# Selective-scan output sum: pre-adding some state products on GpSimd before the TensorE accumulation, with the matching semaphore counts

A Trainium2 kernel in raw Bass, reviewed for correctness before it was run.

## The reference

~~~python
import numpy as np
import jax
import jax.numpy as jnp
def _softmax(x, axis=-1):
    return jax.nn.softmax(x, axis=axis)
def _gelu(x):
    return jax.nn.gelu(x, approximate=True)
def _silu(x):
    return jax.nn.silu(x)
def _sigmoid(x):
    return jax.nn.sigmoid(x)
def _layernorm(x, axis=-1, eps=1e-05):
    m = jnp.mean(x, axis=axis, keepdims=True)
    v = jnp.var(x, axis=axis, keepdims=True)
    return (x - m) / jnp.sqrt(v + eps)
def _scatter_add(tgt, idx, src, axis=0):
    return tgt.at[idx].add(src)
def _segment_sum(src, seg, n):
    return jax.ops.segment_sum(src, seg, n)
kernel_name = 'mk_lm_tower_d1_tok_ids768_r4_7f8bb7'
def setup_inputs(seed: int=0):
    np.random.seed(seed)
    _w = jnp.asarray
    def _rec_inputs():
        import jax
        import jax.numpy as jnp
        _rk = jax.random.key(seed)
        x = jax.random.randint(jax.random.fold_in(_rk, 1), (4, 1024), 0, 31983, jnp.int32)
        return x
    x = _rec_inputs()
    def _L0_tok_setup():
        import jax, jax.numpy as jnp
        import numpy as np
        NUM_EMBEDDINGS = 8000
        EMBED_DIM = 192
        BATCH, POS = (2, 512)
        INIT_RANGE = 0.02
        key = jax.random.key(seed)
        kx, kw = jax.random.split(key)
        x = jax.random.randint(kx, (BATCH, POS), 0, NUM_EMBEDDINGS, dtype=jnp.int64 if jax.config.jax_enable_x64 else jnp.int32)
        W = jax.random.normal(kw, (NUM_EMBEDDINGS, EMBED_DIM), dtype=jnp.float32) * INIT_RANGE
        return {'x': x, 'W': W}
    _L0_tok_all = _L0_tok_setup()
    _L0_tok_in = {k: v for k, v in _L0_tok_all.items() if k in ('W',)}
    del _L0_tok_all
    def _L0_attn_setup():
        import jax, jax.numpy as jnp
        import numpy as np
        D_MODEL = 192
        EXPAND = 2
        D_INNER = EXPAND * D_MODEL
        N_STATE = 16
        D_CONV = 4
        DT_RANK = 48
        B, L = (2, 512)
        def _layernorm(x, w, b, eps=1e-05):
            mu = jnp.mean(x, axis=-1, keepdims=True)
            var = jnp.mean(jnp.square(x - mu), axis=-1, keepdims=True)
            return (x - mu) * jax.lax.rsqrt(var + eps) * w + b
        def _selective_scan(u, delta, A, Bm, Cm, Dv):
            deltaA = jnp.exp(delta[..., None] * A)
            deltaB_u = delta[..., None] * Bm[:, :, None, :] * u[..., None]
            def step(h, t):
                dA_t, dBu_t, C_t = t
                h = dA_t * h + dBu_t
                y = jnp.einsum('bdn,bn->bd', h, C_t)
                return (h, y)
            h0 = jnp.zeros(u.shape[:1] + A.shape, u.dtype)
            _, ys = jax.lax.scan(step, h0, (deltaA.transpose(1, 0, 2, 3), deltaB_u.transpose(1, 0, 2, 3), Cm.transpose(1, 0, 2)))
            y = ys.transpose(1, 0, 2)
            return y + u * Dv
        key = jax.random.key(seed)
        ks = jax.random.split(key, 10)
        g = lambda k, shape, s=0.02: jax.random.normal(k, shape, dtype=jnp.float32) * s
        A_log = jnp.log(jnp.tile(jnp.arange(1, N_STATE + 1, dtype=jnp.float32), (D_INNER, 1)))
        return {'x': jax.random.normal(ks[0], (B, L, D_MODEL), dtype=jnp.float32), 'ln_w': jnp.ones((D_MODEL,), jnp.float32), 'ln_b': jnp.zeros((D_MODEL,), jnp.float32), 'in_proj_w': g(ks[1], (2 * D_INNER, D_MODEL)), 'conv_w': g(ks[2], (D_INNER, 1, D_CONV), 0.2), 'conv_b': jnp.zeros((D_INNER,), jnp.float32), 'x_proj_w': g(ks[3], (DT_RANK + 2 * N_STATE, D_INNER)), 'dt_proj_w': g(ks[4], (D_INNER, DT_RANK), 0.1), 'dt_proj_b': g(ks[5], (D_INNER,), 0.5), 'A_log': A_log, 'D_param': jnp.ones((D_INNER,), jnp.float32), 'out_proj_w': g(ks[6], (D_MODEL, D_INNER))}
    _L0_attn_all = _L0_attn_setup()
    _L0_attn_in = {k: v for k, v in _L0_attn_all.items() if k in ('ln_w', 'ln_b', 'in_proj_w', 'conv_w', 'conv_b', 'x_proj_w', 'dt_proj_w', 'dt_proj_b', 'A_log', 'D_param', 'out_proj_w')}
    del _L0_attn_all
    def _L0_ffn_setup():
        import jax, jax.numpy as jnp
        import numpy as np
        D_MODEL, D_FF, N_EXPERTS, TOP_K = (192, 768, 8, 2)
        B, S = (2, 256)
        LN_EPS = 1e-05
        def _layernorm(x, gamma, beta):
            mu = jnp.mean(x, axis=-1, keepdims=True)
            var = jnp.mean(jnp.square(x - mu), axis=-1, keepdims=True)
            return (x - mu) * jax.lax.rsqrt(var + LN_EPS) * gamma + beta
        key = jax.random.key(seed)
        k1, k2, k3, k4 = jax.random.split(key, 4)
        return {'hidden_states': jax.random.normal(k1, (B, S, D_MODEL), dtype=jnp.float32), 'ln_gamma': jnp.ones((D_MODEL,), dtype=jnp.float32), 'ln_beta': jnp.zeros((D_MODEL,), dtype=jnp.float32), 'router_w': jax.random.normal(k2, (D_MODEL, N_EXPERTS), dtype=jnp.float32) * 0.02, 'w1': jax.random.normal(k3, (N_EXPERTS, D_MODEL, D_FF), dtype=jnp.float32) * 0.02, 'w2': jax.random.normal(k4, (N_EXPERTS, D_FF, D_MODEL), dtype=jnp.float32) * 0.02}
    _L0_ffn_all = _L0_ffn_setup()
    _L0_ffn_in = {k: v for k, v in _L0_ffn_all.items() if k in ('ln_gamma', 'ln_beta', 'router_w', 'w1', 'w2')}
    del _L0_ffn_all
    return {'x': x, 'L0_tok_W': _L0_tok_in['W'], 'L0_attn_ln_w': _L0_attn_in['ln_w'], 'L0_attn_ln_b': _L0_attn_in['ln_b'], 'L0_attn_in_proj_w': _L0_attn_in['in_proj_w'], 'L0_attn_conv_w': _L0_attn_in['conv_w'], 'L0_attn_conv_b': _L0_attn_in['conv_b'], 'L0_attn_x_proj_w': _L0_attn_in['x_proj_w'], 'L0_attn_dt_proj_w': _L0_attn_in['dt_proj_w'], 'L0_attn_dt_proj_b': _L0_attn_in['dt_proj_b'], 'L0_attn_A_log': _L0_attn_in['A_log'], 'L0_attn_D_param': _L0_attn_in['D_param'], 'L0_attn_out_proj_w': _L0_attn_in['out_proj_w'], 'L0_ffn_ln_gamma': _L0_ffn_in['ln_gamma'], 'L0_ffn_ln_beta': _L0_ffn_in['ln_beta'], 'L0_ffn_router_w': _L0_ffn_in['router_w'], 'L0_ffn_w1': _L0_ffn_in['w1'], 'L0_ffn_w2': _L0_ffn_in['w2']}
def reference(x, L0_tok_W, L0_attn_ln_w, L0_attn_ln_b, L0_attn_in_proj_w, L0_attn_conv_w, L0_attn_conv_b, L0_attn_x_proj_w, L0_attn_dt_proj_w, L0_attn_dt_proj_b, L0_attn_A_log, L0_attn_D_param, L0_attn_out_proj_w, L0_ffn_ln_gamma, L0_ffn_ln_beta, L0_ffn_router_w, L0_ffn_w1, L0_ffn_w2):
    import jax
    import jax.numpy as jnp
    def _L0_tok_ref(x, W):
        import jax, jax.numpy as jnp
        import numpy as np
        NUM_EMBEDDINGS = 8000
        EMBED_DIM = 192
        BATCH, POS = (2, 512)
        INIT_RANGE = 0.02
        onehot = jax.nn.one_hot(x, NUM_EMBEDDINGS, dtype=W.dtype)
        return jnp.einsum('bpn,nd->bpd', onehot, W)
    def _L0_attn_ref(x, ln_w, ln_b, in_proj_w, conv_w, conv_b, x_proj_w, dt_proj_w, dt_proj_b, A_log, D_param, out_proj_w):
        import jax, jax.numpy as jnp
        import numpy as np
        D_MODEL = 192
        EXPAND = 2
        D_INNER = EXPAND * D_MODEL
        N_STATE = 16
        D_CONV = 4
        DT_RANK = 48
        B, L = (2, 512)
        def _layernorm(x, w, b, eps=1e-05):
            mu = jnp.mean(x, axis=-1, keepdims=True)
            var = jnp.mean(jnp.square(x - mu), axis=-1, keepdims=True)
            return (x - mu) * jax.lax.rsqrt(var + eps) * w + b
        def _selective_scan(u, delta, A, Bm, Cm, Dv):
            deltaA = jnp.exp(delta[..., None] * A)
            deltaB_u = delta[..., None] * Bm[:, :, None, :] * u[..., None]
            def step(h, t):
                dA_t, dBu_t, C_t = t
                h = dA_t * h + dBu_t
                y = jnp.einsum('bdn,bn->bd', h, C_t)
                return (h, y)
            h0 = jnp.zeros(u.shape[:1] + A.shape, u.dtype)
            _, ys = jax.lax.scan(step, h0, (deltaA.transpose(1, 0, 2, 3), deltaB_u.transpose(1, 0, 2, 3), Cm.transpose(1, 0, 2)))
            y = ys.transpose(1, 0, 2)
            return y + u * Dv
        xn = _layernorm(x, ln_w, ln_b)
        xr = xn @ in_proj_w.T
        xin, res = jnp.split(xr, 2, axis=-1)
        xc = xin.transpose(0, 2, 1)
        xc = jax.lax.conv_general_dilated(xc, conv_w, window_strides=(1,), padding=[(D_CONV - 1, 0)], dimension_numbers=('NCH', 'OIH', 'NCH'), feature_group_count=D_INNER)
        xc = xc + conv_b[None, :, None]
        xin = jax.nn.silu(xc.transpose(0, 2, 1))
        A = -jnp.exp(A_log)
        dbc = xin @ x_proj_w.T
        dt, Bm, Cm = jnp.split(dbc, [DT_RANK, DT_RANK + N_STATE], axis=-1)
        delta = jax.nn.softplus(dt @ dt_proj_w.T + dt_proj_b)
        y = _selective_scan(xin, delta, A, Bm, Cm, D_param)
        y = y * jax.nn.silu(res)
        return y @ out_proj_w.T
    def _L0_ffn_ref(hidden_states, ln_gamma, ln_beta, router_w, w1, w2):
        import jax, jax.numpy as jnp
        import numpy as np
        D_MODEL, D_FF, N_EXPERTS, TOP_K = (192, 768, 8, 2)
        B, S = (2, 256)
        LN_EPS = 1e-05
        def _layernorm(x, gamma, beta):
            mu = jnp.mean(x, axis=-1, keepdims=True)
            var = jnp.mean(jnp.square(x - mu), axis=-1, keepdims=True)
            return (x - mu) * jax.lax.rsqrt(var + LN_EPS) * gamma + beta
        Bz, Sz, D = hidden_states.shape
        residual = hidden_states
        x = _layernorm(hidden_states, ln_gamma, ln_beta)
        tokens = x.reshape(-1, D)
        T = tokens.shape[0]
        logits = tokens @ router_w
        probs = jax.nn.softmax(logits, axis=-1)
        topw, topi = jax.lax.top_k(probs, TOP_K)
        topw = topw / jnp.sum(topw, axis=-1, keepdims=True)
        gates = jnp.zeros((T, N_EXPERTS), dtype=tokens.dtype)
        gates = gates.at[jnp.arange(T)[:, None], topi].set(topw)
        h = jnp.einsum('td,edf->etf', tokens, w1)
        h = jax.nn.silu(h)
        y = jnp.einsum('etf,efd->etd', h, w2)
        out = jnp.einsum('te,etd->td', gates, y)
        return residual + out.reshape(Bz, Sz, D)
    h = _L0_tok_ref(x, L0_tok_W)
    h = h + _L0_attn_ref(_layernorm(h, axis=-1), L0_attn_ln_w, L0_attn_ln_b, L0_attn_in_proj_w, L0_attn_conv_w, L0_attn_conv_b, L0_attn_x_proj_w, L0_attn_dt_proj_w, L0_attn_dt_proj_b, L0_attn_A_log, L0_attn_D_param, L0_attn_out_proj_w)
    h = h + _L0_ffn_ref(_layernorm(h, axis=-1), L0_ffn_ln_gamma, L0_ffn_ln_beta, L0_ffn_router_w, L0_ffn_w1, L0_ffn_w2)
    return h
_drawn_inputs = setup_inputs
def setup_inputs(seed=0):
    import zlib
    import numpy as np
    out = dict(_drawn_inputs(seed))
    spreads = {'L0_attn_ln_w': (1.0, 0.2),
     'L0_attn_ln_b': (0.0, 0.1),
     'L0_attn_conv_b': (0.0, 0.1),
     'L0_attn_D_param': (1.0, 0.2),
     'L0_ffn_ln_gamma': (1.0, 0.2),
     'L0_ffn_ln_beta': (0.0, 0.312)}
    factors = {'L0_attn_x_proj_w': 8.0,
     'L0_attn_dt_proj_w': 8.0,
     'L0_attn_dt_proj_b': 8.0,
     'L0_attn_A_log': 8.0}
    for name, (base, spread) in spreads.items():
        noise = np.random.default_rng([zlib.crc32(name.encode()), seed]).standard_normal(out[name].shape)
        drawn = base * np.exp(spread * noise) if base else spread * noise
        out[name] = jnp.asarray(drawn.astype(out[name].dtype))
    for name, factor in factors.items():
        out[name] = (out[name] * factor).astype(out[name].dtype)
    return out
~~~

## The kernel before

This version passed the check below.

Parts that the change does not touch are left out, as marked.

~~~python
from contextlib import ExitStack
import numpy as np
import concourse.bass as bass
from concourse import mybir
F32 = mybir.dt.float32
BF16 = mybir.dt.bfloat16
U32 = mybir.dt.uint32
I32 = mybir.dt.int32
ALU = mybir.AluOpType
ACT = mybir.ActivationFunctionType
AX_X = mybir.AxisListType.X
P = 128
VOCAB = 8000
D = 192
DH = D - P
DI = 384
MT = DI // P
N = 16
TAPS = 4
R = 48
BATCH, SEQ = 4, 1024
TOK = BATCH * SEQ
CH = 512
TPC = CH // P
HALVES = SEQ // CH
NCH = TOK // CH
GT = TOK // P
DFF, E = 768, 8
FT = DFF // P
EPS = 1e-5
DT0, B0, C0, XR = 0, 64, 96, 112
CG = 2
ROW_ID, ROW_W, ROW_E, ROW = D, D + 1, D + 3, D + 5
TS = 256
TT = TS // P
LIST = TOK + TS
PAD_ROW = E * LIST
NT = 40
assert (2 * TOK + E * (TS - 1)) // TS < NT and NT % 4 == 0
HALO = TAPS - 1
HS = 4
AHEAD = 3
PAST = 0x7FFFFFFF
EXP_LN = "natural_log_exp_and_others"
ORDER = ["pre CONV2", "post OUT0", "post OUT1", "pre RES0", "pre XP", "pre RES1", "pre DT0", "pre DT1",
         "post TA", "post TB", "pre DT2", "pre RES2", "post LOGITS", "early TA", "early TB", "early IN0",
         "early IN1", "early IN2", "post RANKS", "early CONV0", "early CONV1"]
USES = len(ORDER)
EARLY = [x[6:] for x in ORDER if x.startswith("early ")]
PRE = [x[4:] for x in ORDER if x.startswith("pre ")]
POST = [x[5:] for x in ORDER if x.startswith("post ")]
assert len(ORDER) == len(EARLY) + len(PRE) + len(POST)
EMPTY = ("RANKS",)
FIRST_USE = len(POST) - len(EMPTY)
FIRST_SCAN = 2 * len(EARLY) + len(PRE)
def bank_of(b, i):
    return i % 2, b * USES + i // 2
def pre_use(b, r, what):
    k = 2 * b + r if isinstance(b, int) else 2
    if what in EARLY:
        if k == 0:
            return bank_of(0, FIRST_USE + EARLY.index(what))
        if k == 1:
            return bank_of(0, FIRST_USE + len(EARLY) + len(PRE) + EARLY.index(what))
        at = ORDER.index("early " + what)
        return bank_of(b, FIRST_SCAN + (r - 2) * USES + at)
    if k == 0:
        return bank_of(0, FIRST_USE + len(EARLY) + PRE.index(what))
    if k == 1:
        return bank_of(0, FIRST_USE + 2 * len(EARLY) + len(PRE) + PRE.index(what))
    return bank_of(b, FIRST_SCAN + (r - 1) * USES + ORDER.index("pre " + what))
def post_use(b, r, what):
    if isinstance(b, int) and 2 * b + r >= NCH - 2:
        return bank_of(0, FIRST_SCAN + (NCH - 1) * USES + (2 * b + r - NCH + 2) * len(POST) + POST.index(what))
    return bank_of(b, FIRST_SCAN + (r + 1) * USES + ORDER.index("post " + what))
def settle(eng, passed):
    eng.sem_inc(passed, 1)
def mamba_moe(nc, ids, emb, c128, ident_d, sel_d, before_d, w_in, w_x, w_dt, w_out, router_w, w1, w2,
              out, c_scratch, lists):
    with ExitStack() as ctx:
        def sb(name, shape, dt=F32, stack=ctx):
            return stack.enter_context(nc.sbuf_tensor(name, shape, dt))
        def ps(name, shape, stack=ctx):
            return stack.enter_context(nc.psum_tensor(name, shape, F32))
        def sem(name):
            return ctx.enter_context(nc.semaphore(name))
        ids_sb = sb("ids_sb", [P, GT], I32)
        h_all = sb("h_all", [P, GT + TPC, D])
        ident = sb("ident", [P, P])
        minus_half = sb("minus_half", [P, TPC])
        class Norm:
# ... lines 92 to 129 left out
        def layer_norm_stats(dve, w, src, k):
# ... lines 131 to 138 left out
            dve.wait_ge(w.aggr_done, k + 1)
            nc.vector.tensor_scalar(w.var_eps[:, :], w.mv[:, :, 1], EPS, None, ALU.add).then_inc(w.var_ready, 1)
        def layer_norm_power(pool, w, k):
            pool.wait_ge(w.var_ready, k + 1)
            nc.gpsimd.tensor_tensor(w.rstd[:, :], w.var_eps[:, :], minus_half[:, :], ALU.pow)\
                .then_inc(w.rstd_done, 1)
        def layer_norm_apply(dve, w, src, dst, k):
# ... lines 146 to 151 left out
        with ExitStack() as mctx:
# ... lines 153 to 177 left out
            hst = sb("hst", [P, 2, MT, CH], F32, mctx)
            hc = sb("hc", [P, HS, MT, CH], F32, mctx)
            h_last = sb("h_last", [P, MT, N], F32, mctx)
            yg = sp_one
# ... lines 182 to 203 left out
            fills = sb("fills", [P, E, TOK // TS], F32, mctx)
            tiles_of = sb("tiles_of", [P, E], F32, mctx)
            tile_end = sb("tile_end", [P, E], F32, mctx)
            fit = sb("fit", [P, NT, E], F32, mctx)
            row_f = sb("row_f", [P, NT], F32, mctx)
            idle = sb("idle", [P, NT], F32, mctx)
            run = sb("run", [P, GT + 1, E], F32, mctx)
            work = [ps(f"work{k}", [P, CH], mctx) for k in range(2)]
            b_bc = ps("b_bc", [P, CH], mctx)
            decay_ps = ps("decay_ps", [P, 2, CH], mctx)
            decay_sb = sb("decay_sb", [P, CH], F32, mctx)
            decay = [decay_ps[:, 0, :], decay_ps[:, 1, :], decay_sb[:, :]]
            y_ps = ps("y_ps", [P, MT, CH], mctx)
            filled = [sem(f"work_filled{k}") for k in range(2)]
            freed = [sem(f"work_freed{k}") for k in range(2)]
            diag_ready = sem("diag_ready")
            a_exp_done = sem("a_exp_done")
            a_ready = sem("a_ready")
            halo_ready = sem("halo_ready")
            silu_done = sem("silu_done")
            rows_ready = sem("rows_ready")
            split_step = sem("split_step")
            parts_ready = sem("parts_ready")
            c_stored = sem("c_stored")
            c_loaded = [sem(f"c_loaded{k}") for k in range(2)]
            abs_done = sem("abs_done")
            exp_done = sem("exp_done")
            one_done = sem("one_done")
            ln_done = sem("ln_done")
            sp_step = sem("sp_step")
            delta_ready = sem("delta_ready")
            du_ready = sem("du_ready")
            b_bc_ready = sem("b_bc_ready")
            dbu_ready = sem("dbu_ready")
            decay_ready = sem("decay_ready")
            scanned = sem("scanned")
            last_saved = sem("last_saved")
            hc_ready = sem("hc_ready")
            hc_added = sem("hc_added")
            gated = sem("gated")
            iota_ready = sem("iota_ready")
            start_ready = sem("start_ready")
            residual_added = sem("residual_added")
            stored = sem("stored")
            soft_step = sem("soft_step")
            prob_exp = sem("prob_exp")
            top_step = sem("top_step")
            pick_step = sem("pick_step")
            picked = sem("picked")
            slot_step = sem("slot_step")
            rank_step = sem("rank_step")
            slots_ready = sem("slots_ready")
            table_step = sem("table_step")
            block = mctx.enter_context(nc.Block())
            def no(b, r):
                return b * 2 + r
            @block.sync
            def _(sp):
                sp.dma_start(ids_sb[:, :], ids).then_inc(ids_in, 16)
                for dst, src in ((vec[:, :], c128), (ident[:, :], ident_d), (sel[:, :, :], sel_d),
                                 (w_in_a[:, :], w_in[0:P, :]), (w_in_b[:, :], w_in[P:D, :]),
                                 (w_x_sb[:, :, :], w_x.rearrange("(m p) r -> p m r", p=P)),
                                 (w_dt_sb[:, :], w_dt), (before[:, :], before_d),
                                 (router_a[:, :], router_w[0:P, :]), (router_b[:, :], router_w[P:D, :]),
                                 (w_out_sb[:, :, :], w_out.rearrange("(m p) r -> p m r", p=P))):
                    sp.dma_start(dst, src).then_inc(weights_in, 16)
                def spread_c(b, r, first=False):
                    c, s = no(b, r), r % 2
                    sp.wait_ge(rows_ready, 2 * c + 2)
                    sp.dma_start(c_scratch[s], c_rows[:, :]).then_inc(c_stored, 16)
                    sp.wait_ge(c_stored, 16 * c + 16)
                    settle(sp, passed)
                    for g in range(N // CG):
                        if not (first and g < 2):
                            sp.wait_ge(hc_ready, c * N + (g - 1) * CG + 2)
                            settle(sp, passed)
                        src = c_scratch[s:s + 1, g * CG:(g + 1) * CG, :].broadcast_to([P, CG, CH])
                        sp.dma_start(c_bc[:, g % 2, :, :], src).then_inc(c_loaded[g % 2], 16)
                def store_residual(b, r):
# ... lines 283 to 306 left out
                sp.wait_ge(padded, 16 * (E + 1))
            @block.gpsimd
            def _(pool):
                nc.gpsimd.memset(minus_half[:, :], -0.5).then_inc(half_ready, 1)
                nc.gpsimd.iota(expert_no[:, :], [[1, E]], base=0, channel_multiplier=0,
                               allow_small_or_imprecise_dtypes=True)
                nc.gpsimd.iota(list_start[:, :], [[LIST, E]], base=0, channel_multiplier=0,
                               allow_small_or_imprecise_dtypes=True)
                nc.gpsimd.iota(tile_no[:, :], [[TS, NT]], base=0, channel_multiplier=0,
                               allow_small_or_imprecise_dtypes=True)
                nc.gpsimd.iota(token_no[:, :], [[P, GT]], base=0, channel_multiplier=1).then_inc(iota_ready, 1)
                nc.gpsimd.memset(pad[:, :, :], 0.0).then_inc(pad_zero, 1)
                pool.wait_ge(pad_zero, 1)
                nc.gpsimd.iota(pad[:, :, ROW_ID:ROW_ID + 1].bitcast(I32), [[0, TT]], base=TOK, channel_multiplier=0)\
                    .then_inc(pad_ready, 1)
                pool.wait_ge(ids_in, 16)
                for g in range(GT):
                    if g in (0, TPC):
                        pool.wait_ge(h_zero, 1 if g == 0 else 2)
                    if g == 2 * TPC:
                        pool.wait_ge(half_ready, 1)
                    if g >= 2 * TPC and g % 2 == 0 and (g - 2 * TPC) // 2 < 4:
                        layer_norm_power(pool, pre_norm, (g - 2 * TPC) // 2)
                    nc.gpsimd.indirect_dma_start(
                        h_all[:, g, :], None, emb, bass.IndirectOffsetOnAxis(ids_sb[:, g:g + 1].bitcast(U32), 0),
                        bounds_check=VOCAB - 1, oob_is_err=False).then_inc(gathered[min(g // TPC, 2)], 16)
                def scatter(b, r, k):
                    s, choice, i = r % 2, k // TPC, k % TPC
                    nc.gpsimd.indirect_dma_start(
                        lists, bass.IndirectOffsetOnAxis(slot[:, s, choice, i:i + 1], 0), row[:, s, i, :], None,
                        bounds_check=E * LIST - 1, oob_is_err=False).then_inc(scattered[s], 16)
                def scan_chunk(b, r, first=False, last=False):
                    c, s = no(b, r), r % 2
                    for n in range(N):
                        q = c * N + n
                        if n == 0 and not first:
                            pool.wait_ge(slots_ready, c)
                        if n % CG == 0:
                            g = n // CG
                            pool.wait_ge(c_loaded[g % 2], 16 * (N // CG // 2 * c + g // 2 + 1))
                            settle(pool, passed)
                        pool.wait_ge(scanned, MT * (q + 2))
                        if s == 0:
                            settle(pool, passed)
                            nc.gpsimd.tensor_copy(h_last[:, :, n:n + 1], hst[:, n % 2, :, CH - 1:CH])\
                                .then_inc(last_saved, 1)
                        pool.wait_ge(hc_added, q + 1)
                        nc.gpsimd.tensor_tensor(hc[:, n % HS, :, :], hst[:, n % 2, :, :],
                                                c_bc[:, (n // CG) % 2, n % CG:n % CG + 1, :].broadcast_to([P, MT, CH]),
                                                ALU.mult).then_inc(hc_ready, 1)
                        if not last and n in (3, 6):
                            layer_norm_power(pool, pre_norm, 2 * (c + 2) + (n == 6))
                        if not first and n in (5, 7):
                            layer_norm_power(pool, post_norm, 2 * (c - 1) + (n == 7))
                        if not first and 6 <= n < 14:
                            scatter(b, r - 2, n - 6)
                scan_chunk(0, 0, first=True)
                with pool.Fori(0, BATCH - 1) as b:
                    scan_chunk(b, 1)
                    scan_chunk(b, 2)
                scan_chunk(BATCH - 1, 1, last=True)
                pool.wait_ge(slots_ready, NCH)
                for k in range(2 * TPC):
                    scatter(BATCH - 1, 0, k)
                for step in range(2):
                    layer_norm_power(pool, post_norm, 2 * (NCH - 1) + step)
                pool.wait_ge(slots_ready, NCH + 1)
                for k in range(2 * TPC):
                    scatter(BATCH - 1, 1, k)
                pool.wait_ge(scattered[0], 16 * 2 * TPC * BATCH)
                pool.wait_ge(scattered[1], 16 * 2 * TPC * (BATCH + 1))
            @block.scalar
            def _(act):
                act.wait_ge(weights_in, 16 * 11)
                nc.scalar.preload_act_table_set(EXP_LN)
                nc.scalar.activation(a_exp[:, :, :], a_log, ACT.Exp).then_inc(a_exp_done, 1)
                act.wait_ge(a_exp_done, 1)
                nc.scalar.mul(a_neg[:, :, :], a_exp[:, :, :], -1.0).then_inc(a_ready, 1)
                act.wait_ge(a_ready, 1)
                def evacuate(b, r, u, dst, r0=0, r1=P, **kw):
                    k, uses = pre_use(b, r, u)
                    act.wait_ge(filled[k], uses + 1)
                    func = ACT.Identity if kw else ACT.Copy
                    nc.scalar.activation(dst, work[k][r0:r1, :], func, **kw).then_inc(freed[k], 1)
                def post_norm_out(b, r):
                    for what, dst, r1, part in (("TA", xm_a, P, 0), ("TB", xm_b, DH, 1)):
                        k, uses = post_use(b, r, what)
                        act.wait_ge(filled[k], uses + 1)
                        nc.scalar.activation(dst[:, :], work[k][0:r1, :], ACT.Identity,
                                             scale=gamma[part], bias=beta[part]).then_inc(freed[k], 1)
# ... lines 397 to 418 left out
                def rows_out(b, r):
# ... lines 420 to 422 left out
                    nc.scalar.activation(b_rows[:, :], work[k][B0:B0 + N, :], ACT.Copy).then_inc(rows_ready, 1)
                    if not (isinstance(c, int) and c == 0):
                        act.wait_ge(c_stored, 16 * c)
                    nc.scalar.activation(c_rows[:, :], work[k][C0:C0 + N, :], ACT.Copy).then_inc(rows_ready, 1)
# ... lines 427 to 441 left out
                def softplus_ln(b, r):
                    act.wait_ge(sp_step, 2 * no(b, r) + 1)
                    nc.scalar.activation(sp_one[:, :, :], sp_one[:, :, :], ACT.Ln).then_inc(ln_done, 1)
                def scan_chunk(b, r, first=False, last=False):
                    c, s = no(b, r), r % 2
                    act.wait_ge(delta_ready, c + 1)
                    for n in range(N):
# ... lines 449 to 453 left out
                        if last and n == 3:
                            nc.scalar.activation(gres[:, s, :, :], gres[:, s, :, :], ACT.Silu).then_inc(silu_done, 1)
                            nc.scalar.preload_act_table_set(EXP_LN)
                        if not first and n == 10:
                            post_norm_out(b, r - 1)
                        if not first and n == 12:
                            router_exp(b, r - 1)
                        if n in (0, 1):
# ... lines 462 to 519 left out
                router_exp(BATCH - 1, 1)
            @block.tensor
            def _(pe):
                pe.wait_ge(weights_in, 16 * 11)
# ... lines 524 to 531 left out
                def turn(b, r, part):
# ... lines 533 to 536 left out
                    for i in range(TPC):
                        mm = nc.tensor.transpose(work[k][0:rows, i * P:(i + 1) * P],
                                                 x1[:, i, c0:c0 + rows], ident[:, :])
                    mm.then_inc(filled[k], 1)
                def project_in(b, r, u, m):
                    if u == "IN0":
                        moved(b, r, "TA")
                        moved(b, r, "TB")
                    k = claim(pre_use(b, r, u))
                    nc.tensor.matmul(work[k][:, :], w_in_a[:, m * P:(m + 1) * P], xn_a[:, :], start=True, stop=False)
                    nc.tensor.matmul(work[k][:, :], w_in_b[:, m * P:(m + 1) * P], xn_b[:, :], start=False, stop=True)\
                        .then_inc(filled[k], 1)
                def convolve(b, r, m):
                    moved(b, r, f"IN{m}")
                    k = claim(pre_use(b, r, f"CONV{m}"))
                    for tap in range(TAPS):
                        mm = nc.tensor.matmul(work[k][:, :], conv_diag[:, m, tap, :], xin[:, m, tap:tap + CH],
                                              start=(tap == 0), stop=(tap == TAPS - 1))
                    mm.then_inc(filled[k], 1)
                def project_x(b, r):
                    c = no(b, r)
                    pe.wait_ge(silu_done, 2 * c + 1)
                    k = claim(pre_use(b, r, "XP"))
                    for m in range(MT):
                        mm = nc.tensor.matmul(work[k][0:XR, :], w_x_sb[:, m, :], u_sb[:, r % 2, m, :],
                                              start=(m == 0), stop=(m == MT - 1))
                    mm.then_inc(filled[k], 1)
                def project_dt(b, r, m):
                    moved(b, r, "XP")
                    k = claim(pre_use(b, r, f"DT{m}"))
                    nc.tensor.matmul(work[k][:, :], w_dt_sb[:, m * P:(m + 1) * P], dt_sb[:, :],
                                     start=True, stop=True).then_inc(filled[k], 1)
                def post_turn(b, r):
                    pe.wait_ge(post_norm.norm_done, 2 * no(b, r) + 2)
                    for what, c0, rows in (("TA", 0, P), ("TB", P, DH)):
                        k = claim(post_use(b, r, what))
                        settle(pe, passed)
                        for i in range(TPC):
                            mm = nc.tensor.transpose(work[k][0:rows, i * P:(i + 1) * P],
                                                     row[:, r % 2, i, c0:c0 + rows], ident[:, :])
                        mm.then_inc(filled[k], 1)
                def route(b, r):
                    for what in ("TA", "TB"):
# ... lines 580 to 582 left out
                    for i in range(TPC):
                        for part, (xm, rt) in enumerate(((xm_a, router_a), (xm_b, router_b))):
                            mm = nc.tensor.matmul(work[k][:, i * E:(i + 1) * E], xm[:, i * P:(i + 1) * P], rt[:, :],
                                                  start=(part == 0), stop=(part == 1))
                    mm.then_inc(filled[k], 1)
                def rank(b, r):
                    pe.wait_ge(picked, no(b, r) + 1)
                    k = claim(post_use(b, r, "RANKS"))
                    both = pick[:, 2, :, :].rearrange("p i e -> p (i e)")
                    nc.tensor.matmul(work[k][:, 0:TPC * E], before[:, :], both, start=True, stop=True)
                    nc.tensor.matmul(work[k][:, TPC * E:2 * TPC * E], ones[:, :], both, start=True, stop=True)\
                        .then_inc(filled[k], 1)
                def project_out(b, r, pair):
                    pe.wait_ge(gated, no(b, r) + 1)
                    k = claim(post_use(b, r, f"OUT{pair}"))
                    for i in range(2):
                        t = (2 * pair + i) * P
                        for m in range(MT):
                            mm = nc.tensor.matmul(work[k][:, i * D:(i + 1) * D], yg[:, m, t:t + P],
                                                  w_out_sb[:, m, :], start=(m == 0), stop=(m == MT - 1))
                    mm.then_inc(filled[k], 1)
                def broadcast_b(b, r, n):
                    if n >= N:
                        r, n = r + 1, n - N
                    c = no(b, r)
                    if n == 0:
                        pe.wait_ge(parts_ready, c + 1)
                    pe.wait_ge(dbu_ready, c * N + n + 1)
                    nc.tensor.matmul(b_bc[:, :], sel[:, n, :], b_parts[:, r % 2, :], start=True, stop=True)\
                        .then_inc(b_bc_ready, 1)
                def skip(b, r):
                    c = no(b, r)
                    if not (isinstance(c, int) and c == 0):
                        pe.wait_ge(gated, c)
                    for m in range(MT):
                        nc.tensor.matmul(y_ps[:, m, :], d_diag[:, m, :], u_sb[:, r % 2, m, :], start=True, stop=False)
                def scan_chunk(b, r, first=False, last=False):
                    c = no(b, r)
                    if first:
                        for n in range(AHEAD):
                            broadcast_b(b, r, n)
                    for n in range(N):
                        if n == 0:
                            broadcast_b(b, r, AHEAD)
                            skip(b, r)
                        pe.wait_ge(hc_ready, c * N + n + 3)
                        for m in range(MT):
                            mm = nc.tensor.matmul(y_ps[:, m, :], ident[:, :], hc[:, n % HS, m, :],
                                                  start=False, stop=(n == N - 1))
                        mm.then_inc(hc_added, 1)
                        if n > 0 and not (last and n + AHEAD >= N):
                            broadcast_b(b, r, n + AHEAD)
                        if not first:
                            if n in (2, 3):
                                project_out(b, r - 1, n - 2)
                            if n == 8:
                                post_turn(b, r - 1)
                            if n == 10:
                                route(b, r - 1)
                        if not last:
                            if n == 1:
                                convolve(b, r + 1, 2)
                            if n == 4:
                                project_in(b, r + 1, "RES0", MT)
                            if n == 5:
                                project_x(b, r + 1)
                            if n == 6:
                                project_in(b, r + 1, "RES1", MT + 1)
                            if n == 7:
                                project_dt(b, r + 1, 0)
                                project_dt(b, r + 1, 1)
                            if n == 9:
                                project_dt(b, r + 1, 2)
                                project_in(b, r + 1, "RES2", MT + 2)
                            if n == 10:
                                turn(b, r + 2, 0)
                            if n == 11:
                                turn(b, r + 2, 1)
                            if n == 12:
                                project_in(b, r + 2, "IN0", 0)
                                project_in(b, r + 2, "IN1", 1)
                            if n == 13:
                                project_in(b, r + 2, "IN2", 2)
                        if n == 13:
                            if first:
                                k = claim(post_use(b, r - 1, "RANKS"))
                                pe.sem_inc(filled[k], 1)
                                pe.sem_inc(freed[k], 1)
                            else:
                                rank(b, r - 1)
                        if not last and n in (14, 15):
                            convolve(b, r + 2, n - 14)
                for part in range(2):
# ... lines 676 to 703 left out
            def _(dve):
# ... lines 705 to 713 left out
                nc.vector.memset(xin[:, :, 0:HALO], 0.0).then_inc(halo_ready, 1)
                for reads in (last_saved, hc_ready):
                    nc.vector.sem_inc(reads, 2)
                nc.vector.sem_inc(scanned, MT)
                nc.vector.sem_inc(hc_added, HS)
                nc.vector.sem_inc(dbu_ready, 1)
                for k in range(2):
                    had = len(range(k, FIRST_USE, 2))
                    nc.vector.sem_inc(filled[k], had)
                    nc.vector.sem_inc(freed[k], had + 1)
                dve.wait_ge(weights_in, 16 * 11)
                for m in range(MT):
                    for tap in range(TAPS):
                        nc.vector.tensor_scalar(conv_diag[:, m, tap, :], ident[:, :], conv_w[:, m, tap:tap + 1],
                                                None, ALU.mult)
                    last_diag = nc.vector.tensor_scalar(d_diag[:, m, :], ident[:, :], d_par[:, m, :], None, ALU.mult)
                last_diag.then_inc(diag_ready, 1)
                x1_tiles = [x1[:, i, :] for i in range(TPC)]
                def norm_source(b, r):
                    return [h_all[:, bass.ds((no(b, r)) * TPC + i, 1), :].rearrange("p a d -> p (a d)")
                            if not isinstance(b, int) else h_all[:, no(b, r) * TPC + i, :] for i in range(TPC)]
                def norm_stats(b, r, step):
                    layer_norm_stats(dve, pre_norm, norm_source(b, r) if step == 0 else x1_tiles, 2 * no(b, r) + step)
                def norm_apply(b, r, step):
                    if step == 0 and not (isinstance(b, int) and no(b, r) == 0):
                        pb, pr = (b, r - 1)
                        k, uses = pre_use(pb, pr, "TB")
                        dve.wait_ge(filled[k], uses + 1)
                    layer_norm_apply(dve, pre_norm, norm_source(b, r) if step == 0 else x1_tiles, x1_tiles,
                                     2 * no(b, r) + step)
                def next_halo(b, r):
# ... lines 745 to 796 left out
                def post_norm_mid(b, r):
# ... lines 798 to 800 left out
                    h = h_all[:, bass.ds(c * TPC, TPC), :]
                    nc.vector.tensor_tensor(h, h, x3[:, :, :], ALU.add).then_inc(residual_added, 1)
                    layer_norm_stats(dve, post_norm, x3_tiles, 2 * c + 1)
                def post_norm_last(b, r):
# ... lines 805 to 821 left out
                def choose(b, r):
                    c, s = no(b, r), r % 2
                    t = top_step
                    dve.wait_ge(prob_exp, c + 1)
                    nc.vector.tensor_reduce(col[:, 1, :], prob[:, 1, :, :], AX_X, ALU.add).then_inc(t, 1)
                    dve.wait_ge(t, 8 * c + 1)
                    nc.vector.reciprocal(col[:, 2, :], col[:, 1, :]).then_inc(t, 1)
# ... lines 829 to 841 left out
                    last.then_inc(t, 1)
                    nc.vector.tensor_tensor(col[:, 0, :], top[:, :, 0], top[:, :, 1], ALU.add).then_inc(t, 1)
                    dve.wait_ge(t, 8 * c + 6)
                    nc.vector.reciprocal(col[:, 1, :], col[:, 0, :]).then_inc(t, 1)
# ... lines 846 to 860 left out
                def find_slots(b, r):
# ... lines 862 to 864 left out
                    for i in range(TPC):
# ... lines 866 to 868 left out
                        nc.vector.tensor_tensor(run_next, run_now, work[k][:, (TPC + i) * E:(TPC + i + 1) * E],
                                                ALU.add).then_inc(rank_step, 1)
                        dve.wait_ge(rank_step, 6 * c + i + 1)
                    nc.vector.tensor_tensor(place[:, :, :], run[:, bass.ds(c * TPC, TPC), :],
                                            work[k][:, 0:TPC * E].rearrange("p (i e) -> p i e", e=E),
                                            ALU.add).then_inc(rank_step, 1)
                    dve.wait_ge(rank_step, 6 * c + 5)
                    settle(dve, freed[k])
# ... lines 877 to 879 left out
                    dve.wait_ge(rank_step, 6 * c + 6)
                    nc.vector.tensor_reduce(slot_f[:, :, :], placed[:, :, :, :], AX_X, ALU.add).then_inc(slot_step, 1)
                    dve.wait_ge(slot_step, c + 1)
                    nc.vector.tensor_copy(slot[:, s, :, :], slot_f[:, :, :]).then_inc(slots_ready, 1)
                def gate(b, r):
                    c = no(b, r)
                    dve.wait_ge(hc_added, (c + 1) * N + HS)
                    dve.wait_ge(silu_done, 2 * c + (2 if isinstance(c, int) and c == NCH - 1 else 3))
                    nc.vector.tensor_tensor(yg[:, :, :], y_ps[:, :, :], gres[:, r % 2, :, :], ALU.mult)\
                        .then_inc(gated, 1)
                def add_out(b, r, pair):
# ... lines 891 to 893 left out
                    nc.vector.tensor_tensor(h, h, work[k][:, 0:2 * D].rearrange("p (a d) -> p a d", a=2),
                                            ALU.add).then_inc(freed[k], 1)
                def scan_chunk(b, r, first=False, last=False):
                    c, s = no(b, r), r % 2
                    dve.wait_ge(du_ready, c + 1)
                    if s == 1:
                        dve.wait_ge(last_saved, (b + 1) * N + 2)
                    for n in range(N):
# ... lines 902 to 909 left out
                        dve.wait_ge(dbu_ready, q + 2)
                        dve.wait_ge(hc_ready, q + 1)
                        if s == 0:
                            dve.wait_ge(last_saved, (b + r // 2) * N + n + 1)
# ... lines 914 to 1008 left out
        with ExitStack() as fctx:
# ... lines 1010 to 1034 left out
            FP = FT // 2
# ... lines 1036 to 1073 left out
            @block2.gpsimd
            def _(pool):
                def send(q, i):
                    j = q * 4 + i
                    for t in range(TT):
                        pool.wait_ge(y_gated, (j * TT) + t + 3)
                        if not (isinstance(j, int) and j * TT + t == 0):
                            pool.wait_ge(y_sent, (j * TT + t) * 16)
                        settle(pool, passed)
                        nc.gpsimd.indirect_dma_start(
                            out, bass.IndirectOffsetOnAxis(xt[:, i, t, ROW_ID:ROW_ID + 1].bitcast(U32), 0),
                            ys[:, i % 2, t, :], None, bounds_check=TOK - 1, oob_is_err=False,
                            compute_op=ALU.add).then_inc(y_sent, 16)
                for i in range(4):
                    send(0, i)
                with pool.Fori(1, NT // 4) as q:
                    for i in range(4):
                        send(q, i)
                pool.wait_ge(y_sent, NT * TT * 16)
            @block2.scalar
            def _(act):
# ... lines 1095 to 1123 left out
            def _(pe):
                def turn(q, i):
# ... lines 1126 to 1129 left out
                    for t in range(TT):
                        nc.tensor.transpose(tr[i % 2][:, t * P:(t + 1) * P], xt[:, i, t, 0:P], ident[:, :])
                        mm = nc.tensor.transpose(tr[i % 2][0:DH, TS + t * P:TS + (t + 1) * P], xt[:, i, t, P:D],
                                                 ident[:, :])
                    mm.then_inc(turned, 1)
                def first_product(q, i):
                    j = q * 4 + i
                    pe.wait_ge(xt_moved, j + 3)
                    pe.wait_ge(w1_in[i], (q + 1) * 32)
                    for f in range(FT):
# ... lines 1140 to 1146 left out
                        if f % 2:
                            mm.then_inc(hid_filled, 1)
                def second_product(q, i):
                    j = q * 4 + i
# ... lines 1151 to 1153 left out
                    for t in range(TT):
                        for f in range(FT):
                            mm = nc.tensor.matmul(yp[i % 2][:, t * D:(t + 1) * D], hid[:, i % 2, f, t * P:(t + 1) * P],
                                                  w2_sb[:, i, f, :], start=(f == 0), stop=(f == FT - 1))
                    mm.then_inc(y_filled, 1)
                def at_tile(stage, q, i):
                    stage(q, i) if i < 4 else stage(q + 1, i - 4)
# ... lines 1161 to 1200 left out
def kernel(**inputs):
# ... lines 1202 to 1244 left out
    for name, x in arrays.items():
        fed[name] = np.ascontiguousarray(x)
        args.append(nc.dram_tensor(name, x.shape, mybir.dt.from_np(x.dtype), kind="ExternalInput").ap())
    out = nc.dram_tensor("out", (TOK, D), F32, kind="ExternalOutput").ap()
    c_scratch = nc.dram_tensor("c_scratch", (HALVES, N, CH), F32, kind="Internal").ap()
    lists = nc.dram_tensor("lists", ((E * LIST + TS), ROW), F32, kind="Internal").ap()
# ... lines 1251 to 1254 left out
~~~

## The change

In each chunk, TensorE sums sixteen state products into `y_ps` with three identity matmuls per state. For the states named in `PAIRS`, GpSimd now adds the previous product into the current one in place, so TensorE issues one set of matmuls for two states. A new semaphore `pair_added` hands the summed slot to TensorE. `hc_added` rises by two for a pair, so the slot-reuse waits and the wait in `gate` keep their totals.

~~~diff
--- before.py
+++ after.py
@@ -38,8 +38,9 @@
 NT = 40
 assert (2 * TOK + E * (TS - 1)) // TS < NT and NT % 4 == 0
 HALO = TAPS - 1
 HS = 4
+PAIRS = (1, 13, 15)
 AHEAD = 3
 PAST = 0x7FFFFFFF
 EXP_LN = "natural_log_exp_and_others"
 ORDER = ["pre CONV2", "post OUT0", "post OUT1", "pre RES0", "pre XP", "pre RES1", "pre DT0", "pre DT1",
@@ -239,8 +240,9 @@
             scanned = sem("scanned")
             last_saved = sem("last_saved")
             hc_ready = sem("hc_ready")
             hc_added = sem("hc_added")
+            pair_added = sem("pair_added")
             gated = sem("gated")
             iota_ready = sem("iota_ready")
             start_ready = sem("start_ready")
             residual_added = sem("residual_added")
@@ -353,8 +355,12 @@
                         pool.wait_ge(hc_added, q + 1)
                         nc.gpsimd.tensor_tensor(hc[:, n % HS, :, :], hst[:, n % 2, :, :],
                                                 c_bc[:, (n // CG) % 2, n % CG:n % CG + 1, :].broadcast_to([P, MT, CH]),
                                                 ALU.mult).then_inc(hc_ready, 1)
+                        if n in PAIRS:
+                            pool.wait_ge(hc_ready, q + 3)
+                            nc.gpsimd.tensor_tensor(hc[:, n % HS, :, :], hc[:, n % HS, :, :], hc[:, (n - 1) % HS, :, :],
+                                                    ALU.add).then_inc(pair_added, 1)
                         if not last and n in (3, 6):
                             layer_norm_power(pool, pre_norm, 2 * (c + 2) + (n == 6))
                         if not first and n in (5, 7):
                             layer_norm_power(pool, post_norm, 2 * (c - 1) + (n == 7))
@@ -624,13 +630,17 @@
                     for n in range(N):
                         if n == 0:
                             broadcast_b(b, r, AHEAD)
                             skip(b, r)
-                        pe.wait_ge(hc_ready, c * N + n + 3)
-                        for m in range(MT):
-                            mm = nc.tensor.matmul(y_ps[:, m, :], ident[:, :], hc[:, n % HS, m, :],
-                                                  start=False, stop=(n == N - 1))
-                        mm.then_inc(hc_added, 1)
+                        if n in PAIRS:
+                            pe.wait_ge(pair_added, c * len(PAIRS) + PAIRS.index(n) + 1)
+                        elif n + 1 not in PAIRS:
+                            pe.wait_ge(hc_ready, c * N + n + 3)
+                        if n + 1 not in PAIRS:
+                            for m in range(MT):
+                                mm = nc.tensor.matmul(y_ps[:, m, :], ident[:, :], hc[:, n % HS, m, :],
+                                                      start=False, stop=(n == N - 1))
+                            mm.then_inc(hc_added, 2 if n in PAIRS else 1)
                         if n > 0 and not (last and n + AHEAD >= N):
                             broadcast_b(b, r, n + AHEAD)
                         if not first:
                             if n in (2, 3):
~~~

## The check

The check is the build for the chip, then a run in the instruction-level simulator with its race detector on. The run must end, and the outputs must be finite and agree with the reference within bounds. The ways it can end:

A. it passes
B. a data race: two accesses to the same memory (SBUF, PSUM or DRAM) that nothing orders, a PSUM bank conflict among them
C. a semaphore race: a wait that different increments can meet, or an increment or clear that is not ordered with a wait and can change what the wait sees
D. deadlock or hang: instructions wait on each other for ever, whether the build finds the cycle, the simulator stops, or the run times out
E. NaN or inf turns up in an output or on the way
F. wrong values: finite, but they differ from the reference by more than the check allows
G. a read of memory that was never written or still holds another tile's data, or an access out of bounds
H. the build refuses the kernel: no space, an operand or instruction that the hardware rules do not allow, or a check of the builder such as low-precision accumulation
I. the chip stops the program with an error

## The review, before the run

**Slots of `hc` (highest risk).** GpSimd writes slot `n % HS`, and TensorE reads it.
- The vector engine seeds `hc_added` with HS = 4. Product q waits for `hc_added >= q + 1`, which means that add q-4 has finished.
- The pair 0/1 takes the count from 16c+4 directly to 16c+6. Product 4 waits for 16c+5, so it passes only after the combined matmul.
- For a pair ending at q, slot (n-1)%HS is rewritten by product q+3, which waits for q+4. Before the pair's matmul the count is q+3, and after it q+5. The in-place add has therefore finished reading that slot.
- Slot n%HS is rewritten by product q+4, which waits for q+5. That is also safe.
- Across the chunk boundary, product 0 needs old state 12 (delivered with 13), and product 2 needs old state 14 (delivered with 15).

**GpSimd reading its own output.** The skill's GPSIMD reference says that Pool program order alone is not a sufficient barrier. Here `pool.wait_ge(hc_ready, q + 3)` is present. The seed of 2 plus q+1 products gives exactly q+3, so both operands have landed. Input and output use the same access pattern, so the in-place form is harmless.

**`pair_added`.** Only GpSimd increments it, three times per chunk. TensorE waits for `c * len(PAIRS) + PAIRS.index(n) + 1`: 1, 2, 3, then 4, 5, 6, up to 24. The loop form with `c` as an expression matches existing ones such as `MT * (q + 2)`.

**Totals.** Ten single states plus three pairs give 10 + 6 = 16 per chunk. `gate` still waits for `(c + 1) * N + HS`, which is met only at state 15's matmul. That matmul also carries `stop=True`, and `skip` still opens the accumulation.

**Waits removed from TensorE at n = 0, 12, 14.**
- `broadcast_b` still has its own `dbu_ready` wait before it overwrites `b_bc`.
- `project_in` and `convolve` use `moved` and `claim`.
- `skip` waits on `gated`.
- None of these reads `hc`, `hst` or `c_bc`, so no visible ordering came only from the removed wait.

**`hst` and `c_bc` reuse.** The DVE's `dve.wait_ge(hc_ready, q + 1)` and SP's `hc_ready` wait still count products. The pair add increments neither and touches neither buffer.

**Deadlock.** The pair add waits only for products already issued on GpSimd, so TensorE's new wait depends on nothing later than product n. The new dependence is that product q+3 now also needs TensorE's other work of step n-1.
- For pair 1, step 0 has nothing after the old matmul place.
- For pair 13, step 12 does broadcast 15, IN0 and IN1. These need dbu 14 and the TA/TB evacuations, while the blocked product is state 0 of the next chunk.
- For pair 15, step 14 does broadcast 17 and CONV0, while the blocked product is state 2 of the next chunk.
- Nothing visible makes that work need those products. The ScalarE evacuation steps are left out, so a small doubt remains.

**Numerics.** The pre-add is one fp32 addition in another order. Indices give slots 0/1, 0/1 and 2/3, all already written. Shapes are [P, MT, CH] on both sides.

**Least trusted place.** `mm.then_inc(hc_added, 2 if n in PAIRS else 1)` is the one construct with no precedent in the shown code. The skill's overview says compute semaphores step by 1, and every other shown compute instruction does so. Larger steps appear only through `sem_inc` (`sem_inc(scanned, MT)`) and DMAs. A builder that refuses the step would stop here. An immediate add of 2 should be encodable, because `sem_inc` already adds 2, 3 and 4. The matmul carrying it is the third of three, so it does not share the instruction with the preceding wait. Only TensorE increments `hc_added` after the seed, so stepping over a value leaves no ambiguity for a `>=` wait.

Chances: A 81%, B 4%, C 4%, D 4%, E 1%, F 1%, G 1%, H 3%, I 1%.

Forecast: A.

## The result

The version passed the check.

## Which parts matter

Each of these was run through the same check:

- the change without its part at lines 357 to 357 (from `if not last and n in (3, 6):`) of the kernel before: deadlocked ("DeadlockException: Deadlock detected! / simulate(): machine quiescent with 31 timeline(s) still parked — deadlock: /   core 0 I-1288: parked on SemWait { wait: SyncWait { sync_type: semaphore, id: 125, ant_name: Some("work_filled1"), wait_mode: sem_ge_imm, wait_value: Some(14), wait_reg: None }, receive_overhead_ns: 8 }")
- the change without its part at lines 628 to 632 (from `pe.wait_ge(hc_ready, c * N + n + 3)`) of the kernel before: failed with a data race ("RaceCondition: Single-core race (core 0) / WRITE(hc) without proper synchronization with prior op READ(hc) which is PE instruction #71, but this WRITE is only synchronized with PE instructions through #62. / Prior Instruction I-2376 :  PE Matmult wait:S[hc_ready]>=4 out=[dt.float32@y_ps_set:[[1536, 128], [1, 512]]] in=[dt.float32@hc_set+1536:[[6144, 128], [1, 512]], dt.float32@ident_set:[[128, 128], [1, 128]]] start_tensor_calc=False stop_tensor_calc=False tile_size=(128, 128) tile_position=(0, 0) ")

## Why

The change moves one hand-over of `hc` from `hc_ready` to `pair_added` and changes how `hc_added` counts. GpSimd's part and TensorE's part were made together. The two runs with a part left out show that neither half stands alone.

**The summed slot, GpSimd to TensorE.** At n = 1, 13 and 15 GpSimd rewrites `hc[:, n % HS, :, :]` in place. TensorE must read after that rewrite, and `pe.wait_ge(pair_added, c * len(PAIRS) + PAIRS.index(n) + 1)` orders the two. The increments are three per chunk, 24 over eight chunks, and the last wait asks for 24.

With the old TensorE code kept, the run reports a race on `hc`. The prior read is a matmul that waits for `hc_ready` >= 4 and reads at `hc_set+1536`. Since `c * N + n + 3` = 4 gives c = 0, n = 1, and one slot is MT * CH = 1536 elements, this is state 1 in slot 1. Product 5 rewrites the same slot but waits for `hc_added` >= 6, which needs that matmul, so the unordered write must be the pair add. Wherever its matmul read after the add, the old code would also have counted state n-1 twice; no run shows that.

**The wait needs its producer.** Without the GpSimd add, `pair_added` stays 0. In TensorE's code at n = 1 the pair wait comes first and `convolve(b, r + 1, 2)` comes after it. The printed parked wait is `work_filled1` >= 14. By `pre_use`, chunk 1's CONV2 is use FIRST_USE + 14 + 8 = 27, so bank 1, count 13, wait 14. Its reader is thus parked on a fill that TensorE issues only after the pair wait. TensorE, held at `pair_added` >= 1, is the holder. The tool text prints one of 31 parked timelines; TensorE's own is inferred from the code.

**Slot reuse.** Product q waits for `hc_added` >= q + 1, with a seed of 4. The pair 0/1 moves the count from 16c+4 to 16c+6, so product 4, which overwrites slot 0, waits for 16c+5 and passes only after the combined matmul. That matmul follows `pair_added`, so the in-place add has finished reading slot 0. At the chunk end, pair 13 lifts the count from 16(c+1) to 16(c+1)+2 and releases the next chunk's products 0 and 1. Pair 15 does the same for products 2 and 3.

**The totals.** `mm.then_inc(hc_added, 2 if n in PAIRS else 1)` gives 10 + 3 * 2 = 16 per chunk, which `gate` needs at `(c + 1) * N + HS`. With a step of 1 the first chunk would end at 4 + 13 = 17, while `gate` waits for 20 and chunk 1's `skip` waits for `gated`: a hang by count (not run).

**Accumulation.** State 15 ends a pair, so its matmul is still issued and carries `stop=True`. The skipped states 0, 12 and 14 enter through the fp32 pre-add, a change of summation order that stayed inside the bounds.

**Operands of the add.** `pool.wait_ge(hc_ready, q + 3)` equals the seed of 2 plus q + 1 products, so both inputs have landed. No run leaves out this line alone, so the evidence does not settle whether the check would have failed without it. Nor does it isolate the removed TensorE waits at n = 0, 12 and 14; the pass shows that the whole ran in the simulator with no race or deadlock reported.

## On a chip

The Trainium skill's page "Trainium Kernel Development and Optimization" lists compute semaphores as incrementing by 1, so the matmul's step of 2 on `hc_added`, accepted by the build and the simulator, is the item to confirm on a chip. The in-place GpSimd add rests on the code: its `hc_ready` wait covers both operands. Nothing shown measures whether the added GpSimd work makes the kernel faster or slower.

## The review in hindsight

The forecast was right. The deciding step was following both counters through a pair with numbers: 16c+4 directly to 16c+6, products 4 and q+3 released only by the combined matmul, and 10 + 6 = 16 for `gate`. It also traced TensorE's remaining work between the old and the new matmul place, which is where a deadlock could have come from, and named the left-out ScalarE lines as the remaining doubt.

Its least trusted place, the increment of 2, was accepted by the build and simulated without a fault.

One statement is broader than its source. The review says Pool program order alone is not a sufficient barrier; the GPSIMD page describes the hazard as reading partitions that a different Q7 core wrote. Here the products and the add cover the same partitions, so each core reads what it wrote itself. The conclusion does not depend on this, because the wait is there.

The run without the TensorE part bears out what is said of `pair_added` under The change: the old `hc_ready` wait does not order TensorE's read with the in-place add. The review did not spell this out.

## What to carry to other kernels

When a second instruction starts to rewrite a buffer in place, its consumer must be ordered after that instruction's completion; the old wait for the first producer's count no longer covers the last write, and the race run shows it. When one instruction retires several items, recount the semaphore per trip and check every wait on it: slot reuse, chunk boundary and end of chunk. A new wait must land together with its increment: the run without the producer stopped, and the wait it printed was on a different semaphore, one that the blocked engine fills later in its code.
